# Expert phase of a routed-MoE kernel: buffering and waits for the weight copies of the mixed (two-expert) blocks

A Trainium2 kernel in raw Bass, reviewed for correctness before it was run.

## The reference

~~~python
import numpy as np
import jax
import jax.numpy as jnp
def _softmax(x, axis=-1):
    return jax.nn.softmax(x, axis=axis)
def _gelu(x):
    return jax.nn.gelu(x, approximate=True)
def _silu(x):
    return jax.nn.silu(x)
def _sigmoid(x):
    return jax.nn.sigmoid(x)
def _layernorm(x, axis=-1, eps=1e-05):
    m = jnp.mean(x, axis=axis, keepdims=True)
    v = jnp.var(x, axis=axis, keepdims=True)
    return (x - m) / jnp.sqrt(v + eps)
def _scatter_add(tgt, idx, src, axis=0):
    return tgt.at[idx].add(src)
def _segment_sum(src, seg, n):
    return jax.ops.segment_sum(src, seg, n)
kernel_name = 'mk_seq_postln_d1_jaxref_r8_03d467'
def setup_inputs(seed: int=0):
    np.random.seed(seed)
    _w = jnp.asarray
    def _L0_attn_setup():
        import jax, jax.numpy as jnp
        import numpy as np
        D_MODEL = 128
        D_INNER = 128
        N_HEADS = 16
        HEAD_DIM = D_INNER // N_HEADS
        D_STATE = 16
        DT_RANK = 16
        CHUNK = 64
        PROJ = 2 * D_INNER + 2 * D_STATE * N_HEADS + DT_RANK
        def _forward(x, W_in, dt_W, dt_b, A_log, D_param, W_out, norm_w):
            B, S, _ = x.shape
            H, P, N, K = (N_HEADS, HEAD_DIM, D_STATE, CHUNK)
            proj = x @ W_in.T
            xp = proj[..., :D_INNER]
            z = proj[..., D_INNER:2 * D_INNER]
            o = 2 * D_INNER
            B_ssm = proj[..., o:o + N * H].reshape(B, S, H, N)
            C_ssm = proj[..., o + N * H:o + 2 * N * H].reshape(B, S, H, N)
            dt_low = proj[..., o + 2 * N * H:]
            dt = jax.nn.softplus(dt_low @ dt_W.T + dt_b)
            xp = xp.reshape(B, S, H, P)
            A = -jnp.exp(A_log)
            nC = S // K
            xc = xp.reshape(B, nC, K, H, P)
            dtc = dt.reshape(B, nC, K, H)
            Bc = B_ssm.reshape(B, nC, K, H, N)
            Cc = C_ssm.reshape(B, nC, K, H, N)
            dA = dtc * A
            dAcs = jnp.cumsum(dA, axis=2)
            Lm = jnp.exp(dAcs[:, :, :, None, :] - dAcs[:, :, None, :, :])
            causal = jnp.tril(jnp.ones((K, K), jnp.float32))
            Lm = Lm * causal[None, None, :, :, None]
            scores = jnp.einsum('bcihn,bcjhn->bcijh', Cc, Bc) * Lm * dtc[:, :, None, :, :]
            y_intra = jnp.einsum('bcijh,bcjhp->bcihp', scores, xc)
            decay_to_end = jnp.exp(dAcs[:, :, -1:, :] - dAcs)
            wx = (dtc * decay_to_end)[..., None] * xc
            chunk_state = jnp.einsum('bckhn,bckhp->bchnp', Bc, wx)
            chunk_decay = jnp.exp(dAcs[:, :, -1, :])
            def step(h, inp):
                d, s = inp
                return (d[:, :, None, None] * h + s, h)
            h0 = jnp.zeros((B, H, N, P), jnp.float32)
            _, h_states = jax.lax.scan(step, h0, (jnp.moveaxis(chunk_decay, 1, 0), jnp.moveaxis(chunk_state, 1, 0)))
            h_states = jnp.moveaxis(h_states, 0, 1)
            y_cross = jnp.einsum('bcthn,bchnp,bcth->bcthp', Cc, h_states, jnp.exp(dAcs))
            y = (y_intra + y_cross).reshape(B, S, H, P)
            y = y + xp * D_param[None, None, :, None]
            y = y.reshape(B, S, D_INNER)
            rms = jnp.sqrt(jnp.mean(y * y, axis=-1, keepdims=True) + 1e-06)
            y = y / rms * norm_w
            y = y * jax.nn.silu(z)
            return y @ W_out.T
        key = jax.random.key(seed)
        ks = jax.random.split(key, 6)
        B, S = (4, 512)
        x = jax.random.normal(ks[0], (B, S, D_MODEL), jnp.float32)
        W_in = jax.random.normal(ks[1], (PROJ, D_MODEL), jnp.float32) * 0.02
        dt_W = jax.random.normal(ks[2], (N_HEADS, DT_RANK), jnp.float32) * 0.1
        dt_b = jax.random.normal(ks[3], (N_HEADS,), jnp.float32) * 0.1
        A_log = jnp.full((N_HEADS,), jnp.log(0.5), jnp.float32)
        D_param = jnp.ones((N_HEADS,), jnp.float32)
        W_out = jax.random.normal(ks[4], (D_MODEL, D_INNER), jnp.float32) * 0.02
        norm_w = jnp.ones((D_INNER,), jnp.float32)
        return dict(x=x, W_in=W_in, dt_W=dt_W, dt_b=dt_b, A_log=A_log, D_param=D_param, W_out=W_out, norm_w=norm_w)
    _L0_attn_in = _L0_attn_setup()
    def _L0_ffn_setup():
        import jax, jax.numpy as jnp
        import numpy as np
        B, L, D = (4, 64, 128)
        E, TOP_K = (16, 4)
        F = 4 * D
        key = jax.random.key(seed)
        ks = jax.random.split(key, 6)
        scale = 0.02
        return {'x': jax.random.normal(ks[0], (B, L, D), jnp.float32), 'keys': jax.random.normal(ks[1], (E, D), jnp.float32), 'w1': jax.random.normal(ks[2], (E, F, D), jnp.float32) * scale, 'b1': jnp.zeros((E, F), jnp.float32), 'w2': jax.random.normal(ks[3], (E, D, F), jnp.float32) * scale, 'b2': jnp.zeros((E, D), jnp.float32), 'rw': jax.random.normal(ks[4], (E, D), jnp.float32) * scale, 'rb': jnp.zeros((E,), jnp.float32)}
    _L0_ffn_in = _L0_ffn_setup()
    _d = {'L0_attn_x': _L0_attn_in['x'], 'L0_attn_W_in': _L0_attn_in['W_in'], 'L0_attn_dt_W': _L0_attn_in['dt_W'], 'L0_attn_dt_b': _L0_attn_in['dt_b'], 'L0_attn_A_log': _L0_attn_in['A_log'], 'L0_attn_D_param': _L0_attn_in['D_param'], 'L0_attn_W_out': _L0_attn_in['W_out'], 'L0_attn_norm_w': _L0_attn_in['norm_w'], 'L0_ffn_keys': _L0_ffn_in['keys'], 'L0_ffn_w1': _L0_ffn_in['w1'], 'L0_ffn_b1': _L0_ffn_in['b1'], 'L0_ffn_w2': _L0_ffn_in['w2'], 'L0_ffn_b2': _L0_ffn_in['b2'], 'L0_ffn_rw': _L0_ffn_in['rw'], 'L0_ffn_rb': _L0_ffn_in['rb']}
    _x0 = _d['L0_attn_x']
    _d['L0_attn_x'] = jax.random.normal(jax.random.fold_in(jax.random.key(seed), 1), (1, 2048, 128), dtype=_x0.dtype)
    del _x0
    return _d
def reference(L0_attn_x, L0_attn_W_in, L0_attn_dt_W, L0_attn_dt_b, L0_attn_A_log, L0_attn_D_param, L0_attn_W_out, L0_attn_norm_w, L0_ffn_keys, L0_ffn_w1, L0_ffn_b1, L0_ffn_w2, L0_ffn_b2, L0_ffn_rw, L0_ffn_rb):
    def _L0_attn_ref(x, W_in, dt_W, dt_b, A_log, D_param, W_out, norm_w):
        import jax, jax.numpy as jnp
        import numpy as np
        D_MODEL = 128
        D_INNER = 128
        N_HEADS = 16
        HEAD_DIM = D_INNER // N_HEADS
        D_STATE = 16
        DT_RANK = 16
        CHUNK = 64
        PROJ = 2 * D_INNER + 2 * D_STATE * N_HEADS + DT_RANK
        def _forward(x, W_in, dt_W, dt_b, A_log, D_param, W_out, norm_w):
            B, S, _ = x.shape
            H, P, N, K = (N_HEADS, HEAD_DIM, D_STATE, CHUNK)
            proj = x @ W_in.T
            xp = proj[..., :D_INNER]
            z = proj[..., D_INNER:2 * D_INNER]
            o = 2 * D_INNER
            B_ssm = proj[..., o:o + N * H].reshape(B, S, H, N)
            C_ssm = proj[..., o + N * H:o + 2 * N * H].reshape(B, S, H, N)
            dt_low = proj[..., o + 2 * N * H:]
            dt = jax.nn.softplus(dt_low @ dt_W.T + dt_b)
            xp = xp.reshape(B, S, H, P)
            A = -jnp.exp(A_log)
            nC = S // K
            xc = xp.reshape(B, nC, K, H, P)
            dtc = dt.reshape(B, nC, K, H)
            Bc = B_ssm.reshape(B, nC, K, H, N)
            Cc = C_ssm.reshape(B, nC, K, H, N)
            dA = dtc * A
            dAcs = jnp.cumsum(dA, axis=2)
            Lm = jnp.exp(dAcs[:, :, :, None, :] - dAcs[:, :, None, :, :])
            causal = jnp.tril(jnp.ones((K, K), jnp.float32))
            Lm = Lm * causal[None, None, :, :, None]
            scores = jnp.einsum('bcihn,bcjhn->bcijh', Cc, Bc) * Lm * dtc[:, :, None, :, :]
            y_intra = jnp.einsum('bcijh,bcjhp->bcihp', scores, xc)
            decay_to_end = jnp.exp(dAcs[:, :, -1:, :] - dAcs)
            wx = (dtc * decay_to_end)[..., None] * xc
            chunk_state = jnp.einsum('bckhn,bckhp->bchnp', Bc, wx)
            chunk_decay = jnp.exp(dAcs[:, :, -1, :])
            def step(h, inp):
                d, s = inp
                return (d[:, :, None, None] * h + s, h)
            h0 = jnp.zeros((B, H, N, P), jnp.float32)
            _, h_states = jax.lax.scan(step, h0, (jnp.moveaxis(chunk_decay, 1, 0), jnp.moveaxis(chunk_state, 1, 0)))
            h_states = jnp.moveaxis(h_states, 0, 1)
            y_cross = jnp.einsum('bcthn,bchnp,bcth->bcthp', Cc, h_states, jnp.exp(dAcs))
            y = (y_intra + y_cross).reshape(B, S, H, P)
            y = y + xp * D_param[None, None, :, None]
            y = y.reshape(B, S, D_INNER)
            rms = jnp.sqrt(jnp.mean(y * y, axis=-1, keepdims=True) + 1e-06)
            y = y / rms * norm_w
            y = y * jax.nn.silu(z)
            return y @ W_out.T
        return _forward(x, W_in, dt_W, dt_b, A_log, D_param, W_out, norm_w)
    def _L0_ffn_ref(x, keys, w1, b1, w2, b2, rw, rb):
        import jax, jax.numpy as jnp
        import numpy as np
        B, L, D = (4, 64, 128)
        E, TOP_K = (16, 4)
        F = 4 * D
        diff = x[:, :, None, :] - keys
        dist2 = jnp.sum(diff * diff, axis=-1)
        logits = -dist2 + jnp.einsum('bld,ed->ble', x, rw) + rb
        topv, topi = jax.lax.top_k(logits, TOP_K)
        w = jax.nn.softmax(topv, axis=-1)
        hidden = jax.nn.gelu(jnp.einsum('bld,efd->blef', x, w1) + b1, approximate=False)
        exp_out = jnp.einsum('blef,edf->bled', hidden, w2) + b2
        sel = jnp.take_along_axis(exp_out, topi[..., None], axis=2)
        fused = jnp.sum(w[..., None] * sel, axis=2)
        return fused
    x = L0_attn_x
    x = _layernorm(x + _L0_attn_ref(x, L0_attn_W_in, L0_attn_dt_W, L0_attn_dt_b, L0_attn_A_log, L0_attn_D_param, L0_attn_W_out, L0_attn_norm_w), axis=-1)
    x = _layernorm(x + _L0_ffn_ref(x, L0_ffn_keys, L0_ffn_w1, L0_ffn_b1, L0_ffn_w2, L0_ffn_b2, L0_ffn_rw, L0_ffn_rb), axis=-1)
    return x
_drawn_inputs = setup_inputs
def setup_inputs(seed=0):
    import zlib
    import numpy as np
    out = dict(_drawn_inputs(seed))
    spreads = {'L0_attn_A_log': (-0.6931471824645996, 0.6),
     'L0_attn_D_param': (1.0, 0.6),
     'L0_attn_norm_w': (1.0, 0.6),
     'L0_ffn_b1': (0.0, 0.336),
     'L0_ffn_b2': (0.0, 0.1),
     'L0_ffn_rb': (0.0, 0.8)}
    factors = {'L0_attn_dt_W': 8.0, 'L0_attn_dt_b': 8.0, 'L0_ffn_rw': 8.0}
    for name, (base, spread) in spreads.items():
        noise = np.random.default_rng([zlib.crc32(name.encode()), seed]).standard_normal(out[name].shape)
        drawn = base * np.exp(spread * noise) if base else spread * noise
        out[name] = jnp.asarray(drawn.astype(out[name].dtype))
    for name, factor in factors.items():
        out[name] = (out[name] * factor).astype(out[name].dtype)
    return out
~~~

## The kernel before

This version deadlocked:

~~~text
DeadlockException: Deadlock detected!
simulate(): machine quiescent with 5 timeline(s) still parked — deadlock:
  core 0 I-2255: parked on SemWait { wait: SyncWait { sync_type: semaphore, id: 194, ant_name: Some("w1_dve"), wait_mode: sem_ge_imm, wait_value: Some(65), wait_reg: None }, receive_overhead_ns: 12 }
  core 0 I-423: parked on SemWait { wait: SyncWait { sync_type: semaphore, id: 200, ant_name: Some("gt_dve"), wait_mode: sem_ge_imm, wait_value: Some(65), wait_reg: None }, receive_overhead_ns: 0 }
  core 0 I-4298: parked on SemWait { wait: SyncWait { sync_type: semaphore, id: 196, ant_name: Some("yb_dve"), wait_mode: sem_ge_imm, wait_value: Some(63), wait_reg: None }, receive_overhead_ns: 11 }
  core 0 I-5489: parked on SemWait { wait: SyncWait { sync_type: semaphore, id: 196, ant_name: Some("yb_dve"), wait_mode: sem_ge_imm, wait_value: Some(62), wait_reg: None }, receive_overhead_ns: 4 }
  core 0 I-5969: parked on SemWait { wait: SyncWait { sync_type: semaphore, id: 197, ant_name: Some("yw_act"), wait_mode: sem_ge_reg, wait_value: None, wait_reg: Some("Pool_tmp_5965") }, receive_overhead_ns: 8 }
  Core 0: DVE waits for an instruction of its own.
  The program has branches, so an instruction said to be still to come may never run.
[cut]
~~~

Parts that the change does not touch are left out, as marked.

~~~python
from contextlib import ExitStack
import numpy as np
import concourse.bass as bass
from concourse import mybir
ALU = mybir.AluOpType
ACT = mybir.ActivationFunctionType
AX_X = mybir.AxisListType.X
F32 = mybir.dt.float32
BF16 = mybir.dt.bfloat16
I32 = mybir.dt.int32
U32 = mybir.dt.uint32
P = 128
D = 128
S = 2048
NT = S // P
H, HD, NS = 16, 8, 16
Q = 64
NC = P // Q
HH = H // 2
HQ = H // 4
E, TOPK, F = 16, 4, 512
HEADS = (0, 1, 2, 3, 8, 9, 10, 11, 4, 5, 6, 7, 12, 13, 14, 15)
FB = F // P
NF, NM = S * TOPK // P, E // 2
NBLK = NF + NM
NBP = NF + 2 * NM
HB = P // 2
WB = F + FB + D
GT = 2
NG = NT // GT
ROW = D + 3 * TOPK
RA, RI, RG = D, D + TOPK, D + 2 * TOPK
SKIP = float(4 * S * TOPK)
EPS_LN, EPS_RMS = 1e-5, 1e-6
class Step:
    def __init__(self, base, unroll, off, peeled):
        self.base, self.unroll, self.off, self.peeled = base, unroll, off, peeled
    def back(self, k):
        return Step(self.base, self.unroll, self.off - k, self.peeled)
    def val(self, mul=1, add=0):
        fixed = self.off * mul + add
        return fixed if self.peeled else self.base * (self.unroll * mul) + fixed
    def count(self):
        return self.val(1, 1)
    def slot(self, ring):
        return self.off % ring
    def dma(self, ring):
        turn = self.off // ring
        return 16 * (turn + 1) if self.peeled else self.base * (16 * (self.unroll // ring)) + 16 * (turn + 1)
    def mixed(self):
        return self.peeled and self.off >= NF
    def entry(self, h):
        return NF + 2 * (self.off - NF) + h
    def rows_got(self, ring):
        if not self.mixed():
            return self.dma(ring)
        return 16 * (NF // ring) + 32 * ((self.off - NF) // ring + 1)
    def live(self, n):
        return not self.peeled or 0 <= self.off < n
    def had(self, k):
        return not self.peeled or self.off >= k
def run_steps(eng, body, n, unroll, lo, last, top=None):
    hi = lo + (n - lo) // unroll * unroll
# ... lines 64 to 81 left out
def const_table():
# ... lines 83 to 94 left out
    cols["eids"] = np.tile(np.arange(E), (P, TOPK)) * 1.0
    cols["ebase"] = np.tile(np.arange(E) * S, (P, 1)) * 1.0
    cols["tokid"] = (np.arange(NT)[None] * P + p)[:, :, None] * TOPK + np.arange(TOPK)[None, None] * 1.0
    cols["tokid"] = cols["tokid"].reshape(P, NT * TOPK)
    half = (p >= NF) * 1.0
    place = p - NF * half
    cols["part"] = p * 1.0
    cols["part64"] = p % HB * 1.0
# ... lines 103 to 115 left out
SMALL = {"dt_b": (0, 16), "A_log": (16, 32), "D_param": (32, 48), "rb": (48, 64), "norm_w": (64, 65)}
def block_and_moe(nc, d, debug=None):
    at, _ = const_table()
    with ExitStack() as ctx:
        def sb(name, shape, dt=F32):
            return ctx.enter_context(nc.sbuf_tensor(name, shape, dt))
        def sem(name):
            return ctx.enter_context(nc.semaphore(name))
# ... lines 124 to 136 left out
        kb = sb("kb", [P, E])
        w1s = sb("w1s", [D, E, WB])
        w2s = sb("w2s", [P, E, FB, D])
        zrow = sb("zrow", [P, ROW])
        shared = sb("shared", [P, 8960])
        used = [0]
        def view(*shape):
            n = int(np.prod(shape))
            a = shared[:, used[0]:used[0] + n]
# ... lines 146 to 152 left out
        xd_all, sil_all = sb("xd_all", [P, NT, D]), sb("sil_all", [P, NT, D])
        dtu, dta, dte, dtl, dts, dA = (view(NT * H) for n in range(6))
        expA = sb("expA", [P, H])
        fC = sb("fC", [P, NT, H])
        fE = sb("fE", [P, NT * H])
        fB = sb("fB", [P, NT, H])
        ts, gs, gx = view(NT, NC, H), view(NT * NC, H), view(NT * NC, H)
        gm = sb("gm", [P, NT * NC, H])
        before = sb("before", [P, P], BF16)
        ones16 = sb("ones16", [P, P], BF16)
        def two(name, shape, dt=F32):
            return [sb(f"{name}{i}", shape, dt) for i in range(2)]
        used[0] = 0
        xT = two("xT", [D, P])
        bs = two("bs", [P, H * NS])
        xz = two("xz", [P, NC, D])
        cb = [view(4, P), view(4, P)]
        cbd = [view(2, NC, HQ * Q) for i in range(2)]
        sc = [view(H, Q) for i in range(2)]
        st = two("st", [P, 2, D // 2])
        hs = two("hs", [P, NC, 2, D // 2])
        yr, ysq, yg, yT = (two(n, [P, D]) for n in ("yr", "ysq", "yg", "yT"))
        ss, ms, rs = (two(n, [P, 1]) for n in ("ss", "ms", "rs"))
        res = two("res", [P, D])
        bn = two("bn", [P, 6])
        mv, vre, rv = two("mv", [P, 2]), two("vre", [P, 1]), two("rv", [P, 1])
        rows = two("rows", [P, ROW])
        x2 = two("x2", [P, D])
        x2T, x2sq = two("x2T", [D, P]), two("x2sq", [P, D])
        xsq = two("xsq", [P, 1])
        x2_all = x_all
        lg = two("lg", [P, E])
        v8, i8 = two("v8", [P, 8]), two("i8", [P, 8], U32)
        nv, gsum, gr = two("nv", [P, 1]), two("gsum", [P, 1]), two("gr", [P, 1])
        ge = two("ge", [P, TOPK])
        oh = two("oh", [P, TOPK, E])
        ohs = two("ohs", [P, TOPK, E])
        msk, acc = two("msk", [P, E], BF16), two("acc", [P, E], BF16)
        pos = two("pos", [P, E])
        slf, sli = two("slf", [P, TOPK]), two("sli", [P, TOPK], I32)
        nbf, cum = sb("nbf", [P, 2, E]), sb("cum", [P, E])
        cnti, nbi = sb("cnti", [P, E], I32), sb("nbi", [P, 2, E], I32)
        fulls, cumu, cumx = sb("fulls", [P, E + 1]), sb("cumu", [P, E]), sb("cumx", [P, E])
        own = sb("own", [P, 2, E])
        cmp_, cnb, eeq, cnn = sb("cmp_", [P, E]), sb("cnb", [P, E]), sb("eeq", [P, E]), sb("cnn", [P, 2, E])
        ev, ib, nbg = sb("ev", [P, 1]), sb("ib", [P, 1]), sb("nbg", [P, 2])
        em, pm = sb("em", [P, NM]), sb("pm", [P, NM])
        ecl, lo_, t1, t2 = (sb(n, [P, 1]) for n in ("ecl", "lo_", "t1", "t2"))
        stt_ = sb("stt_", [P, 1])
        dg = sb("dg", [P, 4, NBP])
        tb = sb("tb", [P, 4, NBP])
        tbi = sb("tbi", [P, 2, NBP], I32)
        rowat = sb("rowat", [P, NBP])
        rp, g1, g2, pen = (sb(n, [P, NBP]) for n in ("rp", "g1", "g2", "pen"))
        warm = sb("warm", [P, 1])
        RB = 4
        used[0] = 0
        xb = [view(ROW) for i in range(RB)]
        xbT = [view(P), view(P)]
        w1c = [view(WB) for i in range(RB)]
        w1d = [view(WB) for i in range(2)]
        w2d = [view(FB, D) for i in range(2)]
        hT = [view(F), view(F)]
        sel8 = two("sel8", [P, 2, TOPK])
        idg = [sb(f"idg{i}", [P, 2]) for i in range(RB)]
        idi = [sb(f"idi{i}", [P, 1], I32) for i in range(RB)]
        yb = [view(D), view(D)]
        yw = [view(D) for i in range(RB)]
        w1f, w2f = w1s[:].rearrange("p e f -> p (e f)"), w2s[:].rearrange("p e f d -> p (e f d)")
        def group_view(a, base, g, width):
            n = GT * width
            return a[:, base + g * n:base + (g + 1) * n].rearrange("p (t w) -> p t w", t=GT)
        y4 = [group_view(w1f, 0, g, TOPK * D) for g in range(NG)]
        s4, o4 = ([group_view(w2f, k * NT * D, g, D) for g in range(NG)] for k in range(2))
        bn4, mv4 = sb("bn4", [P, NT, 6]), sb("mv4", [P, NT, 2])
        ve4, rv4, sh4 = (sb(n, [P, NT]) for n in ("ve4", "rv4", "sh4"))
        bank = [ctx.enter_context(nc.psum_tensor(f"bank{i}", [P, 512], F32)) for i in range(8)]
        xrows = nc.dram_tensor("xrows", (E * S, ROW), F32, kind="Internal").ap()
        yrows = nc.dram_tensor("yrows", (S * TOPK, D), F32, kind="Internal").ap()
        def c(name):
            return cst[:, at[name][0]:at[name][1]]
        def sm(name):
            return small[:, SMALL[name][0]:SMALL[name][1]]
        ident = c("ident")
        XD_BANKS, Z_BANKS = (0, 1, 2, 5), (1, 7, 5, 6)
        ld = {k: sem("ld_" + k) for k in "cst small dtlow xT0 xT1 xT2 xT3 win wout k x w1 w2 b2".split()}
        zero_set, zero_out = sem("zero_set"), sem("zero_out")
        wxd_done, xd_mm, xd_cp, z_mm, sil_act = (sem(n) for n in "wxd_done xd_mm xd_cp z_mm sil_act".split())
        wc_mm, wc_cp, dtp_mm, s0v, s0a, dec_mm, gm_done, bf_done = (
            sem(n) for n in "wc_mm wc_cp dtp_mm s0v s0a dec_mm gm_done bf_done".split())
        ksq_done, ksq_mm, kb_done, wo_done0, clr = (sem(n) for n in "ksq_done ksq_mm kb_done wo_done0 clr".split())
        names = ("xt_act pj_mm cbt_mm sc_mm st_mm yc_mm y_mm yt_mm wo_mm x2t_mm lg_mm pos_mm "
                 "xz_dve y_sc sm0_dve sm1_dve y_add ms_dve yg_dve res_dve ve_dve x2_dve lg_dve oh_dve slot_dve gate_dve row_act "
                 "cb_act bd_act yt_act sq_act b_act x2t_act x2c_act x2k_act ge_act "
                 "pow1 pow2 c_st c_ln c_ra c_rb c_gate h_dve")
        s1 = {n: sem(n) for n in names.split()}
        sent = [sems(f"sent{k}", 2) for k in range(TOPK)]
        cnt_mm, c2, tb_mm, tab_done = (sem(n) for n in "cnt_mm c2 tb_mm tab_done".split())
        names3 = "bt_mm h_mm yb_mm bt_act w1_dve ht_act yb_dve yw_act c_id id_dve gt_dve"
        s3 = {n: sem(n) for n in names3.split()}
        got = sems("got", RB)
        put = sems("put", RB)
        names4 = "sum_fin c_fin sh_fin bn_fin ag_fin ve_fin pow_fin o_fin"
        sf = {n: sem(n) for n in names4.split()}
        y4in, oout = sems("y4in", NG), sem("oout")
        block = ctx.enter_context(nc.Block())
        N1, N3 = NT + 6, NBLK + 2
        LO1, LO3 = 8, 8
        def expert_of(engine, b):
            return expert_at(engine, b.val())
        def expert_at(engine, k):
            _, regs = nc.values_load_multi_w_load_instructions(
                tbi[0:1, 0, bass.ds(k, 1)], engines=[engine], min_val=0,
                max_val=E - 1, skip_runtime_bounds_check_because="the table holds counts cut to E - 1")
            return regs[0]
        @block.sync
        def _(sp):
# ... lines 270 to 279 left out
            sp.dma_start(w1s[:, :, 0:F + FB], d["w1T"]).then_inc(ld["w1"], 16)
            sp.dma_start(w1s[:, :, F + FB:WB], d["b2"].partition_broadcast(P).rearrange("p (e f) -> p e f", e=E)
                         ).then_inc(ld["b2"], 16)
            sp.dma_start(w2s[:], d["w2T"]).then_inc(ld["w2"], 16)
# ... lines 284 to 287 left out
            def rows_in(s):
# ... lines 289 to 301 left out
                sp.dma_start(xb[b.slot(RB)][:], xrows[bass.ds(r, P), :]).then_inc(got[b.slot(RB)], 16)
            run_steps(sp, rows_in, NF, 4, LO3, NBLK)
            for j in range(RB):
                sp.wait_ge(put[j], 16 * ((NBLK + RB - 1 - j) // RB))
# ... lines 306 to 309 left out
        def _(pe):
# ... lines 311 to 339 left out
            def bank_of_z(t, n):
                if t.peeled and t.off == 0:
                    pe.wait_ge(sil_act, n)
            def project_cb(t):
                if t.had(1):
                    pe.wait_ge(s1["bd_act"], t.back(1).count())
                for k, c0 in enumerate((384, 512, 128, 256)):
                    m = mm(bank[2][:, k * P:(k + 1) * P], winT[:, c0:c0 + P], xT_all[:, bass.ds(t.val(P), P)],
                           start=True, stop=True)
# ... lines 349 to 421 left out
                    m.then_inc(s1["sc_mm"], 1)
            def x2_transpose(t):
                pe.wait_ge(s1["x2_dve"], t.count())
                if t.had(0):
                    nxt = t.back(-1)
                    if nxt.live(NT):
                        pe.wait_ge(s1["yt_act"], nxt.count())
                pe.transpose(bank[6][:, P:2 * P], x2[t.slot(2)][:, :], ident).then_inc(s1["x2t_mm"], 1)
            def router(t):
                if t.peeled and not t.back(-1).live(NT):
                    tail_free(t.back(-4))
                pe.wait_ge(s1["x2t_act"], t.count())
                mm(bank[7][:, 384:384 + E], x2T[t.slot(2)][:, :], kw[:, :], start=True, stop=True).then_inc(s1["lg_mm"], 1)
            def positions(t):
                b = t.slot(2)
                if t.peeled and not t.back(-1).live(NT):
                    tail_free(t.back(-5))
                pe.wait_ge(s1["oh_dve"], t.count())
                if t.had(1):
                    pe.wait_ge(s1["c_rb"], t.back(1).val(5, 2))
                mm(bank[7][:, 400:400 + E], before[:, :], msk[b][:, :], start=True, stop=False)
                mm(bank[7][:, 400:400 + E], ones16[:, :], acc[b][:, :], start=False, stop=True).then_inc(s1["pos_mm"], 1)
            def step(s):
                order = ((project, 0), (project_cb, 0), (y_cross, 2), (lambda t: y_intra(t, 0), 2), (states, 1),
                         (lambda t: y_intra(t, 1), 2), (lambda t: scores(t, 0), 1), (y_transpose, 3),
                         (lambda t: y_intra(t, 2), 2), (lambda t: scores(t, 1), 1), (x2_transpose, 4),
                         (lambda t: y_intra(t, 3), 2), (out_product, 3), (router, 4), (positions, 5))
                for fn, lag in order:
                    if s.back(lag).live(NT):
                        fn(s.back(lag))
            pe.wait_ge(ld["win"], 16)
            run_steps(pe, step, NT, 2, LO1, N1)
            pe.wait_ge(s1["c_rb"], (NT - 1) * 5 + 1)
            mm(bank[0][:, 0:E], ones16[:, :], acc[NT % 2][:, :], start=True, stop=True).then_inc(cnt_mm, 1)
            pe.wait_ge(c2, 17)
            mm(bank[0][:, 64:64 + 4 * NBP], c("ones"), dg[:].rearrange("p k b -> p (k b)"),
               start=True, stop=True).then_inc(tb_mm, 1)
            def rows_transpose(b):
                pe.wait_ge(got[b.slot(RB)], b.rows_got(RB))
                if b.had(1):
                    pe.wait_ge(s3["bt_act"], b.back(1).count())
                pe.transpose(bank[0][:, 0:P], xb[b.slot(RB)][:, 0:D], ident).then_inc(s3["bt_mm"], 1)
            def hidden(b):
                u, w = b.slot(2), w1c[b.slot(RB)]
                pe.wait_ge(s3["bt_act"], b.count())
                pe.wait_ge(s3["w1_dve"], b.count())
                if b.had(2):
                    pe.wait_ge(s3["ht_act"], b.back(2).count())
                if b.mixed():
                    for f in range(FB):
                        for h, wh in enumerate((w, w1d[u])):
                            m = mm(bank[1 + u][:, f * P + h * HB:f * P + (h + 1) * HB], wh[:, f * P:(f + 1) * P],
                                   xbT[u][:, h * HB:(h + 1) * HB], start=True, stop=True, skip_group_check=True)
                    m.then_inc(s3["h_mm"], 1)
                    return
                for f in range(FB):
                    m = mm(bank[1 + u][:, f * P:(f + 1) * P], w[:, f * P:(f + 1) * P], xbT[u][:, :], start=True, stop=True)
                m.then_inc(s3["h_mm"], 1)
            def expert_out(b):
                u = b.slot(2)
                if b.mixed():
                    ex = expert_at(mybir.EngineType.PE, b.entry(0))
                    pe.wait_ge(s3["ht_act"], b.count())
                    pe.wait_ge(s3["yb_dve"], b.back(2).count())
                    for f in range(FB):
                        for h in range(2):
                            m = mm(bank[5 + u][h * HB:(h + 1) * HB, 0:D], hT[u][:, f * P + h * HB:f * P + (h + 1) * HB],
                                   w2d[u][:, f, :] if h else w2s[:, bass.ds(ex, 1), f, :], start=(f == 0), stop=(f == FB - 1),
                                   skip_group_check=True)
                    m.then_inc(s3["yb_mm"], 1)
                    return
                ex = expert_of(mybir.EngineType.PE, b)
                pe.wait_ge(s3["ht_act"], b.count())
                if b.had(2):
                    pe.wait_ge(s3["yb_dve"], b.back(2).count())
                for f in range(FB):
                    m = mm(bank[5 + u][:, 0:D], hT[u][:, f * P:(f + 1) * P], w2s[:, bass.ds(ex, 1), f, :],
                           start=(f == 0), stop=(f == FB - 1))
                m.then_inc(s3["yb_mm"], 1)
            def step3(s):
                for fn, lag in ((rows_transpose, -1), (hidden, 0), (expert_out, 1)):
                    if s.back(lag).live(NBLK):
                        fn(s.back(lag))
            pe.wait_ge(tab_done, 1)
            pe.wait_ge(ld["w1"], 16)
            pe.wait_ge(ld["w2"], 16)
            rows_transpose(Step(0, 4, 0, True))
            run_steps(pe, step3, NF - 1, 4, LO3, N3)
            pe.wait_ge(s3["bt_act"], NBLK)
            pe.wait_ge(s3["ht_act"], NBLK)
            pe.wait_ge(s3["yb_dve"], NBLK)
            for g in range(NG):
                mm(bank[g][:, 0:GT * D].rearrange("p (t d) -> p t d", t=GT), ident,
                   x2_all[:, g * GT:(g + 1) * GT, :], start=True, stop=False)
            for g in range(NG):
                pe.wait_ge(y4in[g], 16)
                for k in (2, 3):
                    mm(bank[g][:, 0:GT * D].rearrange("p (t d) -> p t d", t=GT), ident,
                       y4[g][:, :, k * D:(k + 1) * D], start=False, stop=False)
                pe.wait_ge(sf["c_fin"], g + 1)
                mm(bank[g][:, 0:GT * D].rearrange("p (t d) -> p t d", t=GT), ident, s4[g],
                   start=False, stop=True).then_inc(sf["sum_fin"], 1)
        @block.vector
        def _(ve):
# ... lines 526 to 666 left out
            def gated(t):
                b = t.slot(2)
                ve.wait_ge(s1["pow1"], t.count())
                if t.peeled and t.off == 0:
                    ve.wait_ge(sil_act, 4)
                if t.had(2):
# ... lines 673 to 775 left out
            link(ve.tensor_tensor_scan(cum[:], c("ones")[:, 0:E], nbf[:, 0, :], 0.0, ALU.mult, ALU.add))
            link(ts_(fulls[:, 1:E + 1], cum[:], float(NF), None, ALU.min))
            ts_(cumu[:], cumu[:], c("of_half"), None, ALU.mult)
            link(tt(own[:, 1, :], fulls[:, 1:E + 1], fulls[:, 0:E], ALU.subtract))
# ... lines 780 to 790 left out
            link(stt(out=lo_[:], in0=nbg[:, 1:2], scalar=c("past_full"), in1=t2[:], op0=ALU.mult, op1=ALU.add))
            link(stt(out=t1[:], in0=nb_, scalar=c("nlen"), in1=lo_[:], op0=ALU.add, op1=ALU.min))
            link(ts_(stt_[:], t1[:], 0.0, None, ALU.max))
            for k, v in enumerate((ecl, stt_, lo_, nbg)):
                m = ts_(dg[:, k, :], ident[:, 0:NBP], v[:, 0:1], None, ALU.mult)
            link(m)
            ve.wait_ge(tb_mm, 1)
            link(ve.tensor_copy(tb[:].rearrange("p k b -> p (k b)"), bank[0][:, 64:64 + 4 * NBP]))
            link(stt(out=rowat[:], in0=tb[:, 0, :], scalar=float(S), in1=tb[:, 1, :], op0=ALU.mult, op1=ALU.add))
            link(ve.tensor_copy(tbi[:, 0, :], tb[:, 0, :]))
            ve.tensor_copy(tbi[:, 1, :], rowat[:]).then_inc(tab_done, 1)
            ts_(rp[:, 0:NF], tb[:, 1, 0:NF], c("part"), None, ALU.add)
            link(ts_(rp[:, NF:NBP], tb[:, 1, NF:NBP], c("part64"), None, ALU.add))
            link(tt(g1[:], rp[:], tb[:, 2, :], ALU.is_ge))
            link(tt(g2[:], rp[:], tb[:, 3, :], ALU.is_lt))
            link(tt(rp[:], g1[:], g2[:], ALU.mult))
            link(ts_(pen[:], rp[:], -SKIP, SKIP, ALU.mult, ALU.add))
            for h in range(2):
                r = slice(h * HB, (h + 1) * HB)
                ve.tensor_copy(em[r, :], tb[r, 0, NF + h:NBP:2])
                m = ve.tensor_copy(pm[r, :], pen[r, NF + h:NBP:2])
            link(m)
            def ids(b):
                u, r = b.slot(2), b.slot(RB)
                x = xb[r]
                ve.wait_ge(got[r], b.rows_got(RB))
                if b.had(2):
                    ve.wait_ge(s3["gt_dve"], b.back(2).count())
                eid = em[:, b.off - NF:b.off - NF + 1] if b.mixed() else tb[:, 0, bass.ds(b.val(), 1)]
                stt(out=sel8[u][:], in0=x[:, RA:RI].unsqueeze(1).broadcast_to([P, 2, TOPK]), scalar=eid,
                    in1=x[:, RI:ROW].rearrange("p (w k) -> p w k", w=2), op0=ALU.is_equal,
                    op1=ALU.mult).then_inc(s3["c_id"], 1)
                ve.wait_ge(s3["c_id"], b.count())
                if b.had(RB):
                    ve.wait_ge(s3["id_dve"], b.back(RB).count())
                    ve.wait_ge(s3["yw_act"], b.back(RB).count())
                ve.tensor_reduce(idg[r][:], sel8[u][:], AX_X, ALU.add).then_inc(s3["gt_dve"], 1)
            def row_ids(b):
                r = b.slot(RB)
                ve.wait_ge(s3["gt_dve"], b.count())
                if b.had(RB):
                    ve.wait_ge(put[r], b.back(RB).dma(RB))
                skip = pm[:, b.off - NF:b.off - NF + 1] if b.mixed() else pen[:, bass.ds(b.val(), 1)]
                tt(idi[r][:], idg[r][:, 0:1], skip, ALU.add).then_inc(s3["id_dve"], 1)
            def take_w1(b):
                r = b.slot(RB)
                if b.had(RB):
                    ve.wait_ge(s3["ht_act"], b.back(RB).count())
                    ve.wait_ge(s3["yb_dve"], b.back(RB).count())
                if b.mixed():
                    ve.wait_ge(s3["ht_act"], b.back(2).count())
                    ve.wait_ge(s3["yb_dve"], b.back(2).count())
                    if b.off == NF:
                        ve.wait_ge(ld["w2"], 16)
                    for h, to in enumerate((w1c[r], w1d[b.slot(2)])):
                        ex = expert_at(mybir.EngineType.DVE, b.entry(h))
                        ve.tensor_copy(to[:], w1s[:, bass.ds(ex, 1), :].rearrange("p o f -> p (o f)"))
                    ve.tensor_copy(w2d[b.slot(2)][:], w2s[:, bass.ds(ex, 1), :, :].rearrange("p o f d -> p (o f) d")
                                   ).then_inc(s3["w1_dve"], 1)
                    return
                ve.tensor_copy(w1c[r][:], w1s[:, bass.ds(expert_of(mybir.EngineType.DVE, b), 1), :].rearrange("p o f -> p (o f)")
                               ).then_inc(s3["w1_dve"], 1)
            def out_bias(b):
                u = b.slot(2)
                ve.wait_ge(s3["yb_mm"], b.count())
                if b.had(2):
                    ve.wait_ge(s3["yw_act"], b.back(2).count())
                if b.mixed():
                    for h, wh in enumerate((w1c[b.slot(RB)], w1d[u])):
                        r = slice(h * HB, (h + 1) * HB)
                        m = tt(yb[u][r, :], bank[5 + u][r, 0:D], wh[r, F + FB:WB], ALU.add)
                    m.then_inc(s3["yb_dve"], 1)
                    return
                tt(yb[u][:], bank[5 + u][:, 0:D], w1c[b.slot(RB)][:, F + FB:WB], ALU.add).then_inc(s3["yb_dve"], 1)
            def step3(s):
                for fn, lag in ((ids, 0), (take_w1, -1), (row_ids, 2), (out_bias, 2)):
                    if s.back(lag).live(NBLK):
                        fn(s.back(lag))
            ve.wait_ge(ld["w1"], 16)
            ve.wait_ge(ld["b2"], 16)
            take_w1(Step(0, 4, 0, True))
            run_steps(ve, step3, NF - 1, 4, LO3, N3)
            def sums(g):
                ve.wait_ge(y4in[g], 16)
                tt(s4[g], y4[g][:, :, 0:D], y4[g][:, :, D:2 * D], ALU.add).then_inc(sf["c_fin"], 1)
            def stats(g):
                ve.wait_ge(sf["sum_fin"], g + 1)
                for t in range(GT):
                    m = ve.bn_stats(bn4[:, g * GT + t, :], bank[g][:, t * D:(t + 1) * D])
                m.then_inc(sf["bn_fin"], 1)
            def moments(g):
                ve.wait_ge(sf["bn_fin"], g + 1)
                for t in range(GT):
                    m = ve.bn_aggr(mv4[:, g * GT + t, :], bn4[:, g * GT + t, :])
                m.then_inc(sf["ag_fin"], 1)
            def variances(g):
                r = slice(g * GT, (g + 1) * GT)
                ve.wait_ge(sf["ag_fin"], g + 1)
                ts_(ve4[:, r], mv4[:, r, 1:2].rearrange("p t o -> p (t o)"), EPS_LN, None, ALU.add).then_inc(sf["ve_fin"], 1)
            def shifts(g):
                r = slice(g * GT, (g + 1) * GT)
                ve.wait_ge(sf["pow_fin"], g + 1)
                stt(out=sh4[:, r], in0=mv4[:, r, 0:1].rearrange("p t o -> p (t o)"), scalar=-1.0, in1=rv4[:, r],
                    op0=ALU.mult, op1=ALU.mult).then_inc(sf["sh_fin"], 1)
            for g in range(NG + 2):
                for fn, lag in ((sums, 0), (stats, 1), (moments, 1), (variances, 1), (shifts, 2)):
                    if 0 <= g - lag < NG:
                        fn(g - lag)
        @block.scalar
        def _(ac):
            act, cp = ac.activation, ACT.Copy
            def x_copy(t):
                if t.had(2):
                    ac.wait_ge(s1["pj_mm"], t.back(2).count())
                act(xT[t.slot(2)][:], xT_all[:, bass.ds(t.val(P), P)], cp).then_inc(s1["xt_act"], 1)
            ac.wait_ge(ld["xT0"], 16)
            x_copy(Step(0, 2, 0, True))
            x_copy(Step(0, 2, 1, True))
            ac.wait_ge(ld["small"], 16)
# ... lines 910 to 928 left out
            def cb_copy(t):
                if t.had(2):
                    ac.wait_ge(s1["yc_mm"], t.back(2).count())
                    ac.wait_ge(s1["sc_mm"], t.back(2).count())
                if t.peeled and t.off == 0:
                    ac.wait_ge(gm_done, 1)
                ac.wait_ge(s1["cbt_mm"], t.count())
# ... lines 936 to 952 left out
                if t.had(2):
                    ac.wait_ge(s1["ms_dve"], t.back(2).count())
                act(ysq[b][:], yr[b][:], ACT.Square, accum_out=ss[b][:, 0:1]).then_inc(s1["sq_act"], 1)
            def take_b(t):
                b = t.slot(2)
                ac.wait_ge(s1["xz_dve"], t.count())
                if t.had(2):
                    ac.wait_ge(s1["st_mm"], t.back(2).count())
                act(bs[b][:], bank[b][:, 128:384], cp).then_inc(s1["b_act"], 1)
            def row_copy(t):
                b = t.slot(2)
                ac.wait_ge(s1["x2k_act"], t.count())
                if t.had(2):
                    for k in range(TOPK):
                        ac.wait_ge(sent[k][b], t.back(2).dma(2))
                act(rows[b][:, 0:D], x2_all[:, bass.ds(t.val(), 1), :].rearrange("p o d -> p (o d)"),
                    cp).then_inc(s1["row_act"], 1)
            def x2_copy(t):
                b = t.slot(2)
                ac.wait_ge(s1["x2t_mm"], t.count())
                if t.had(2):
                    ac.wait_ge(s1["lg_mm"], t.back(2).count())
                    ac.wait_ge(s1["lg_dve"], t.back(2).count())
                act(x2T[b][:], bank[6][:, P:2 * P], cp).then_inc(s1["x2t_act"], 1)
                act(x2sq[b][:], x2[b][:], ACT.Square, accum_out=xsq[b][:, 0:1]).then_inc(s1["x2c_act"], 1)
            def gate_exp(t):
                b = t.slot(2)
                ac.wait_ge(s1["gate_dve"], t.count())
                if t.had(2):
                    ac.wait_ge(s1["c_rb"], t.back(2).val(5, 5))
                act(ge[b][:], v8[b][:, 0:TOPK], ACT.Exp, bias=nv[b][:, 0:1], accum_out=gsum[b][:, 0:1]).then_inc(s1["ge_act"], 1)
            def step(s):
                for fn, lag in ((square, 3), (take_b, 1), (gate_exp, 6), (x_copy, -2), (cb_copy, 0),
                                (row_copy, 6), (block_diag, 0), (yT_copy, 3), (x2_copy, 4), (x2_keep, 4)):
                    if s.back(lag).live(NT):
                        fn(s.back(lag))
            run_steps(ac, step, NT - 2, 2, LO1, N1)
            act(warm[:], c("ones")[:, 0:1], ACT.Gelu)
            def bt_copy(b):
                ac.wait_ge(s3["bt_mm"], b.count())
                if b.had(2):
                    ac.wait_ge(s3["h_mm"], b.back(2).count())
                act(xbT[b.slot(2)][:], bank[0][:, 0:P], cp).then_inc(s3["bt_act"], 1)
            def gelu(b):
                u, w = b.slot(2), w1c[b.slot(RB)]
                ac.wait_ge(s3["h_mm"], b.count())
                if b.had(2):
                    ac.wait_ge(s3["yb_mm"], b.back(2).count())
                if b.mixed():
                    for f in range(FB):
                        for h, wh in enumerate((w, w1d[u])):
                            at_h = slice(f * P + h * HB, f * P + (h + 1) * HB)
                            m = act(hT[u][:, at_h], bank[1 + u][:, at_h], ACT.Gelu, bias=wh[:, F + f:F + f + 1])
                    m.then_inc(s3["ht_act"], 1)
                    return
                for f in range(FB):
                    m = act(hT[u][:, f * P:(f + 1) * P], bank[1 + u][:, f * P:(f + 1) * P], ACT.Gelu,
                            bias=w[:, F + f:F + f + 1])
                m.then_inc(s3["ht_act"], 1)
            def weigh(b):
                u, r = b.slot(2), b.slot(RB)
                ac.wait_ge(s3["yb_dve"], b.count())
                ac.wait_ge(s3["gt_dve"], b.count())
                if b.had(RB):
                    ac.wait_ge(put[r], b.back(RB).dma(RB))
                act(yw[r][:], yb[u][:], cp, scale=idg[r][:, 1:2]).then_inc(s3["yw_act"], 1)
            def step3(s):
                for fn, lag in ((bt_copy, -1), (gelu, 0), (weigh, 2)):
                    if s.back(lag).live(NBLK):
                        fn(s.back(lag))
            bt_copy(Step(0, 4, 0, True))
            run_steps(ac, step3, NF - 1, 4, LO3, N3)
            for g in range(NG):
                ac.wait_ge(sf["sh_fin"], g + 1)
                for t in range(GT):
                    at_t = g * GT + t
                    m = act(o4[g][:, t, :], bank[g][:, t * D:(t + 1) * D], ACT.Identity, scale=rv4[:, at_t:at_t + 1],
                            bias=sh4[:, at_t:at_t + 1])
                m.then_inc(sf["o_fin"], 1)
                ac.wait_ge(sf["o_fin"], g + 1)
                ac.dma_start(d["out"].rearrange("(g t p) d -> g p t d", g=NG, t=GT)[g], o4[g]).then_inc(oout, 16)
            ac.wait_ge(oout, 16 * NG)
        @block.gpsimd
        def _(po):
            po.wait_ge(ld["cst"], 16)
            mhalf = c("mhalf")[:, 0:1]
            def power(src, dst, ready, done, t):
                po.wait_ge(ready, t.count())
                po.tensor_tensor(dst[t.slot(2)][:], src[t.slot(2)][:], mhalf, ALU.pow).then_inc(done, 1)
            def pow_rms(t):
                if t.had(2):
                    po.wait_ge(s1["yg_dve"], t.back(2).count())
                power(ms, rs, s1["ms_dve"], s1["pow1"], t)
            def pow_ln(t):
                if t.had(2):
                    po.wait_ge(s1["x2_dve"], t.back(2).count())
                power(vre, rv, s1["ve_dve"], s1["pow2"], t)
            def send(t):
                b = t.slot(2)
                wait_apart(po, [(s1["slot_dve"], t.count()), (s1["row_act"], t.count())], zero_out, 16)
                for k in range(TOPK):
# ... lines 1054 to 1061 left out
            def give(b):
                r = b.slot(RB)
                wait_apart(po, [(s3["yw_act"], b.count()), (s3["id_dve"], b.count())], zero_out, 16)
                po.indirect_dma_start(out=yrows, out_offset=bass.IndirectOffsetOnAxis(ap=idi[r][:, 0:1], axis=0),
                                      in_=yw[r][:, :], in_offset=None, bounds_check=S * TOPK - 1,
                                      oob_is_err=False).then_inc(put[r], 16)
            run_steps(po, give, NF, 4, LO3, NBLK)
            for g in range(NG):
                r = slice(g * GT, (g + 1) * GT)
                po.wait_ge(sf["ve_fin"], g + 1)
                po.tensor_tensor(rv4[:, r], ve4[:, r], c("mhalf"), ALU.pow).then_inc(sf["pow_fin"], 1)
_OUT = ((1, 2048, 128), "float32")
def kernel(**inputs):
# ... lines 1075 to 1101 left out
    d = {n: nc.dram_tensor(f"in_{n}", v.shape, _mybir.dt.from_np(v.dtype), kind="ExternalInput").ap() for n, v in host.items()}
    d["out"] = nc.dram_tensor("out_0", (S, D), F32, kind="ExternalOutput").ap()
# ... lines 1104 to 1107 left out
~~~

## The change

The last eight row blocks of the expert phase each hold two 64-row halves for two different experts, so they need a second copy of w1, b1 and b2 (`w1d`) and a second w2 (`w2d`). The change gives `w1d` the same four-slot ring as `w1c`, so the waits on block b-4 that already guard `w1c` guard both. The Vector engine can then fetch weights one block ahead without waiting for its own later bias step. `w2d` stays a pair and is freed by the matmul count of block b-2.

~~~diff
--- before.py
+++ after.py
@@ -209,9 +209,9 @@
         used[0] = 0
         xb = [view(ROW) for i in range(RB)]
         xbT = [view(P), view(P)]
         w1c = [view(WB) for i in range(RB)]
-        w1d = [view(WB) for i in range(2)]
+        w1d = [view(WB) for i in range(RB)]
         w2d = [view(FB, D) for i in range(2)]
         hT = [view(F), view(F)]
         sel8 = two("sel8", [P, 2, TOPK])
         idg = [sb(f"idg{i}", [P, 2]) for i in range(RB)]
@@ -468,9 +468,9 @@
                 if b.had(2):
                     pe.wait_ge(s3["ht_act"], b.back(2).count())
                 if b.mixed():
                     for f in range(FB):
-                        for h, wh in enumerate((w, w1d[u])):
+                        for h, wh in enumerate((w, w1d[b.slot(RB)])):
                             m = mm(bank[1 + u][:, f * P + h * HB:f * P + (h + 1) * HB], wh[:, f * P:(f + 1) * P],
                                    xbT[u][:, h * HB:(h + 1) * HB], start=True, stop=True, skip_group_check=True)
                     m.then_inc(s3["h_mm"], 1)
                     return
@@ -837,13 +837,13 @@
                 if b.had(RB):
                     ve.wait_ge(s3["ht_act"], b.back(RB).count())
                     ve.wait_ge(s3["yb_dve"], b.back(RB).count())
                 if b.mixed():
-                    ve.wait_ge(s3["ht_act"], b.back(2).count())
-                    ve.wait_ge(s3["yb_dve"], b.back(2).count())
                     if b.off == NF:
                         ve.wait_ge(ld["w2"], 16)
-                    for h, to in enumerate((w1c[r], w1d[b.slot(2)])):
+                    if b.off >= NF + 2:
+                        ve.wait_ge(s3["yb_mm"], b.back(2).count())
+                    for h, to in enumerate((w1c[r], w1d[r])):
                         ex = expert_at(mybir.EngineType.DVE, b.entry(h))
                         ve.tensor_copy(to[:], w1s[:, bass.ds(ex, 1), :].rearrange("p o f -> p (o f)"))
                     ve.tensor_copy(w2d[b.slot(2)][:], w2s[:, bass.ds(ex, 1), :, :].rearrange("p o f d -> p (o f) d")
                                    ).then_inc(s3["w1_dve"], 1)
@@ -855,9 +855,9 @@
                 ve.wait_ge(s3["yb_mm"], b.count())
                 if b.had(2):
                     ve.wait_ge(s3["yw_act"], b.back(2).count())
                 if b.mixed():
-                    for h, wh in enumerate((w1c[b.slot(RB)], w1d[u])):
+                    for h, wh in enumerate((w1c[b.slot(RB)], w1d[b.slot(RB)])):
                         r = slice(h * HB, (h + 1) * HB)
                         m = tt(yb[u][r, :], bank[5 + u][r, 0:D], wh[r, F + FB:WB], ALU.add)
                     m.then_inc(s3["yb_dve"], 1)
                     return
@@ -999,9 +999,9 @@
                 if b.had(2):
                     ac.wait_ge(s3["yb_mm"], b.back(2).count())
                 if b.mixed():
                     for f in range(FB):
-                        for h, wh in enumerate((w, w1d[u])):
+                        for h, wh in enumerate((w, w1d[b.slot(RB)])):
                             at_h = slice(f * P + h * HB, f * P + (h + 1) * HB)
                             m = act(hT[u][:, at_h], bank[1 + u][:, at_h], ACT.Gelu, bias=wh[:, F + f:F + f + 1])
                     m.then_inc(s3["ht_act"], 1)
                     return
~~~

## The check

The check is the build for the chip, then a run in the instruction-level simulator with its race detector on. The run must end, and the outputs must be finite and agree with the reference within bounds. The ways it can end:

A. it passes
B. a data race: two accesses to the same memory (SBUF, PSUM or DRAM) that nothing orders, a PSUM bank conflict among them
C. a semaphore race: a wait that different increments can meet, or an increment or clear that is not ordered with a wait and can change what the wait sees
D. deadlock or hang: instructions wait on each other for ever, whether the build finds the cycle, the simulator stops, or the run times out
E. NaN or inf turns up in an output or on the way
F. wrong values: finite, but they differ from the reference by more than the check allows
G. a read of memory that was never written or still holds another tile's data, or an access out of bounds
H. the build refuses the kernel: no space, an operand or instruction that the hardware rules do not allow, or a check of the builder such as low-precision accumulation
I. the chip stops the program with an error

## The review, before the run

**The old stall.** With NF=64, DVE runs `ids(s)`, `take_w1(s+1)`, `row_ids(s-2)`, `out_bias(s-2)` in each step. `take_w1(64)` ran at s=63 and waited `yb_dve` >= 63. That increment comes from `out_bias(62)` at s=64, later on the same engine. Those two waits are gone.

**Remaining waits in `take_w1(b)`, at DVE step b-1.**
- `ht_act` and `yb_dve` >= b-3: `out_bias(b-4)` ran at DVE step b-2, so the `yb_dve` wait is already behind.
- `yb_mm` >= b-1 for b >= 66: this needs `expert_out(b-2)` at PE step b-1, behind `rows_transpose(b)` and `hidden(b-1)`.
- `hidden(b-1)` needs `w1_dve` >= b, given by `take_w1(b-1)` one DVE step earlier.
- `expert_out(b-2)` needs `gelu(b-2)` and `yb_dve` >= b-3, which `out_bias(b-4)` gave at DVE step b-2.
- ACT reaches `gelu(b-2)` after `weigh(b-5)`, which needs `out_bias(b-5)` at DVE step b-3.
- `rows_transpose(b)` needs the load into xb[b%4]. In the old report one engine, by its place SP, is parked on `gt_dve` >= 65, which fits block 68 waiting for `ids(64)`. That is satisfied by DVE step b-4.

For b=66 every needed DVE event falls at step 64 or earlier, while the wait is at step 65. No cycle is left. The tail (steps 72 and 73) gives `row_ids`, `out_bias` and `weigh` for blocks 70 and 71.

**`w1d`.** The ring index is b%4 in all four users: `hidden`, `take_w1`, `out_bias` and `gelu`. Block b-4's readers are PE (before `h_mm`, hence before `ht_act`), ACT (`ht_act`) and DVE (`yb_dve`, on the second half's add). All are covered by the b-3 waits.

**`w2d`.** Two slots, read only by `expert_out`. `yb_mm` >= b-1 covers block b-2. Blocks 64 and 65 are the first users, so skipping the wait is right. `w1_dve` is incremented on the `w2d` copy, the last of three in-order DVE copies, so PE sees all three.

**Space.** The third set of views is 560+256+2576+2576+1024+1024+256+512 = 8784 of 8960 columns. `w2d`, `hT`, `yb` and `yw` move up by 1288. The visible second-phase views end at 5120, and DVE waits `tb_mm`, which follows every second-phase PE read.

**PSUM.** In a mixed `expert_out` the two halves open groups in one bank, both with `start=(f == 0)`, interleaved over f. Their outputs are partitions 0–63 and 64–127. The Trainium skill's PSUM page says a starting matmul clears the written bits only in the quadrants it writes, so neither group clears the other. Banks 5/6 are guarded by `yb_dve` of b-2 and banks 1/2 by `ht_act` of b-2.

**Other buffers, safe.**
- `xbT` by `h_mm`, `hT` by `yb_mm`, `yb` by `yw_act`.
- `yw` and `idi` by `put`; `idg` by `id_dve` and `yw_act`.

**Counts.** `rows_got` gives 256+32 for block 64 and 256+64 for block 68, matching two 16-increments per mixed load. `put` ends at 16*18 per slot, and SP waits exactly that. Only PE raises `yb_mm`, so the new wait is unambiguous.

**Reuse at the end.** `y4` overlays `w1s` and `s4`/`o4` overlay `w2s`. The last `take_w1` precedes `out_bias(71)`, which leads through `weigh`, `give` and `put` to the final loads.

**Values.** `em` and `pm` take entries 64+h, 66+h, … per partition half, matching `entry(h)`. After the loop `ex` is half 1's expert, as `w2d` needs. Capacity also holds, assuming remainders above 64 round up to a full block. With a such remainders and c remainders of 1–64, overflow needs at most 63/64*(a+c) halves, fewer than the 16 available. With no overflow, at most c <= 16 are needed.

**Least trust.** The mixed blocks' arithmetic has never run past the old stall, and part of the table code (`cumx`, `ecl`, the half offsets) is not shown. A slip there would give wrong values.

Chances: A 73%, B 6%, C 1%, D 4%, E 1%, F 11%, G 2%, H 1%, I 1%.

Forecast: A

## The result

The version passed the check. It also gave the right result on a Trainium2 chip.

## Why

**The old stall, placed in code order.** DVE runs `((ids, 0), (take_w1, -1), (row_ids, 2), (out_bias, 2))` in each step. With NF = 64, `take_w1` of block 64 runs in step 63, before that step's `out_bias` of block 61 and a step before `out_bias` of block 62. The old line `ve.wait_ge(s3["yb_dve"], b.back(2).count())` asked there for `yb_dve` >= 63, and block 62's `out_bias` gives the 63rd increment. The waiter stood in front of its own supplier. The report agrees: one timeline is parked on `yb_dve` at 63, and the tool says that DVE waits for an instruction of its own. The wait at 62 also fits, since block 61 had not reached `out_bias` either.

**What replaced it.** In `take_w1` the wait of a mixed block b on its own engine's count is now only `b.back(RB)`, `yb_dve` >= b-3. `out_bias` of block b-4 gives it in step b-2, and `take_w1` of b runs in step b-1. The new wait, `ve.wait_ge(s3["yb_mm"], b.back(2).count())`, points at PE.

For b = 66 it asks for `yb_mm` >= 65, from `expert_out` of block 64 in PE step 65. Ahead of that on PE stands `hidden` of 65, which needs `w1_dve` >= 66, given by DVE in step 64. `expert_out` of 64 itself needs `yb_dve` >= 63, also from DVE step 64. DVE waits in step 65, so all that it owes has been issued.

A slip of one would close a cycle. With `b.back(1)`, `expert_out` of b-1 would be needed, and on PE it stands behind `hidden` of b, which waits for this very `take_w1` (not run).

**Why four slots of `w1d` were needed.** `out_bias` of b-2 runs in step b, after `take_w1` of b in step b-1. With two slots and the old wait simply removed, block 66 would overwrite block 64's b2 before block 64 added it. If the race check did not stop the run first, the values would be finite and, where the two experts differ, wrong (not run). With four slots the former owner is b-4, and the existing `ht_act` and `yb_dve` waits cover its readers.

All four uses had to move together. A reader left at `w1d[u]` would agree for blocks 64, 65, 68 and 69, and read another block's weights for 66, 67, 70 and 71 (not run). The diff changes `hidden`, `take_w1`, `out_bias` and `gelu` alike.

**`w2d` stays at two slots.** Only `expert_out` reads it, and `yb_mm` comes from its last matmul, so a count of b-1 frees the slot of b-2. Blocks 64 and 65 are its first users and need no wait. In the other direction, `w1_dve` sits on the `w2d` copy, the last of three copies.

**PSUM.** In a mixed `expert_out` the two halves interleave accumulation in one bank, each with `start=(f == 0)`. They write partitions 0–63 and 64–127. The Trainium skill's PSUM page states that a starting matmul clears written bits only in the quadrants it writes. Two groups on different partitions of one quadrant are not independent by that page.

**Space.** The third-phase views end at column 8784 of the 8960 in `shared`.

**Not settled.** No run takes one part of the change without the other, so the separate need for each rests on reading. `run_steps`, the body of `rows_in` before its last load and parts of the table code are cut, so their correctness rests on the pass. How many rows of the test data fall in the mixed blocks is not shown.

## On a chip

A simulator pass leaves open whether the hardware keeps the two interleaved accumulation groups of `expert_out` apart in one bank; the Trainium skill's PSUM page says measured trn2 clears written bits per bank and quadrant, which supports it. The chip run gave the right result, so for this kernel and these inputs no fault showed. How the timing compares is not shown.

## The review in hindsight

The forecast was right. The deciding step was to place every supplier by engine step: "For b=66 every needed DVE event falls at step 64 or earlier, while the wait is at step 65." That closes the deadlock suspicion for the new `yb_mm` wait, and the same offsets hold for the later mixed blocks. The check that the ring index is b%4 "in all four users" closed the wrong-value risk of a half-made rename.

One argument is thinner than it reads. For the memory that `w1d` now reaches, the review says that DVE waits `tb_mm`, "which follows every second-phase PE read". It names only PE, although `w1d` now spans columns 3392 to 5968 of `shared` and so overlaps the `sc` views, which end at 5120. Writers of those views are not dealt with. The conclusion held in the run.

## What to carry to other kernels

In a software-pipelined loop, write down for each wait the step in which its supplier is issued and its place within the step; if the supplier is on the same engine and later in code order, the loop stops, as the earlier version did. When a wait is dropped to cure that, find every reader it protected and give the buffer enough slots that the remaining waits cover them, or a new wait that covers them, as `w2d` has here on `yb_mm`. Then check that every use of the buffer took the new ring index, and that the waits for each neighbouring buffer cover all its readers.
